# A change to a kernel

A Trainium2 kernel in Tile. Each change is traced through the code before it is run; then its result is given, and at the end why.

## The inputs

From the reference program:

~~~python
kernel_name = 'mk_flamingo_gated_d2_seqx_r4_308b7f'
~~~

The reference program's inputs, by name, type and shape:

~~~text
x: float32 [4, 512, 512]
ctx_1024: float32 [4, 512, 256]
fside_BxSx2_0: float32 [4, 512, 2]
g_xattn: float32 [2]
g_ffn: float32 [2]
L0_xattn_in_proj_w: float32 [512, 256]
L0_xattn_conv_w: float32 [512, 1, 4]
L0_xattn_conv_b: float32 [512]
L0_xattn_x_proj_w: float32 [48, 512]
L0_xattn_dt_proj_w: float32 [512, 16]
L0_xattn_dt_proj_b: float32 [512]
L0_xattn_A_log: float32 [512, 16]
L0_xattn_D: float32 [512]
L0_ffn_gate_w: float32 [512, 16]
L0_ffn_expert_bias: float32 [16]
L0_ffn_shared_gate_w: float32 [512, 256]
L0_ffn_shared_up_w: float32 [512, 256]
L0_ffn_shared_down_w: float32 [256, 512]
L0_ffn_experts_gate_up: float32 [16, 512, 512]
L0_ffn_experts_down: float32 [16, 256, 512]
L1_xattn_Wq: float32 [512, 512]
L1_xattn_Wkv: float32 [256, 1024]
L1_xattn_Wout: float32 [512, 512]
L1_xattn_bout: float32 [512]
L1_ffn_w1: float32 [2048, 512]
L1_ffn_w2: float32 [512, 2048]
~~~

## The kernel

This version passes the check below. Parts that the changes do not touch are left out, as marked.

~~~python
from contextlib import ExitStack
from itertools import chain
import numpy as np
import concourse.bass as bass
import concourse.tile as tile
from concourse import mybir
from concourse.bass import ds, ts
from concourse.masks import make_identity
from concourse._compat import with_exitstack
F32 = mybir.dt.float32
F32R = mybir.dt.float32r
BF16 = mybir.dt.bfloat16
F16 = mybir.dt.float16
I32 = mybir.dt.int32
AF = mybir.ActivationFunctionType
ALU = mybir.AluOpType
AX = mybir.AxisListType
PSUM = bass.MemoryType.PSUM
P = 128
B, L, D, DC = 4, 512, 512, 256
NT = L // P
NC = D // P
NST, NDT = 16, 16
NE, FE = 16, 256
NSLOT = 2 * B * L // P + NE - 1
NH, HD = 32, 16
FF = 2048
LN_EPS = 1e-5
BIT_EPS = 1e-5
MAGIC = 12582912.0
MAGIC16 = 12608640.0
TWO_PI = 6.283185307179586
# ... lines 33 to 35 left out
PI_IN = 3.1415925
@with_exitstack
def tile_gated_blocks(ctx: ExitStack, tc: tile.TileContext, a: dict, out: bass.AP, upto=None):
    nc = tc.nc
    V, S, T, G = nc.vector, nc.scalar, nc.tensor, nc.gpsimd
    keep = ctx.enter_context(tc.tile_pool(name="keep", bufs=1))
    small = ctx.enter_context(tc.tile_pool(name="small", bufs=3))
    xs = [keep.tile([P, NT, D], F32, name=f"x{b}", tag=f"x{b}") for b in range(B)]
    ident = keep.tile([P, P], F32, name="ident")
    make_identity(nc, ident)
    ones = keep.tile([P, P], F32, name="ones")
    G.memset(ones, 1.0)
    gates = keep.tile([P, 4], F32, name="gates")
    tg = keep.tile([P, 4], F32, name="tg")
    g_scan, g_att, g_moe, g_bit = (tg[:, i : i + 1] for i in range(4))
    w_gate = keep.tile([P, NC, NE], F32, name="w_gate")
    logits = keep.tile([P, B * NT, NE], F32, name="logits")
    xn_rows = nc.dram_tensor("xn_rows", (B * L, D), F32, kind="Internal").ap()
    q_cols = nc.dram_tensor("q_cols", (B, NC, 2, 2, P // 2, L), F32, kind="Internal").ap()
    k_cols = nc.dram_tensor("k_cols", (B, NC, 2, 2, P // 2, L), F32, kind="Internal").ap()
    v_rows = nc.dram_tensor("v_rows", (B * L, NH * 2 * HD), F32, kind="Internal").ap()
    y_rows = nc.dram_tensor("y_rows", (NSLOT * P, D), F32, kind="Internal").ap()
    b_rows = nc.dram_tensor("b_rows", (B, NST, L), F32, kind="Internal").ap()
    def iota(out_, pattern, base, step):
        G.iota(
            out_, pattern=pattern, base=base, channel_multiplier=step,
            allow_small_or_imprecise_dtypes=True,
        )
    def split(pool, src, shape, name, tags=None):
        tags = tags or (f"{name}h", f"{name}l")
        hi = pool.tile(shape, F32R, name=f"{name}h", tag=tags[0])
        lo = pool.tile(shape, F32R, name=f"{name}l", tag=tags[1])
        S.activation(hi, src, AF.Copy)
        V.tensor_tensor(lo, src, hi.bitcast(F32), ALU.subtract)
        return hi, lo
    def rsqrt(v, n, tag):
        r = small.tile([P, n], F32, tag=f"{tag}r", name=f"{tag}r")
        t = small.tile([P, n], F32, tag=f"{tag}t", name=f"{tag}t")
        S.activation(r, v, AF.Ln)
        S.activation(r, r, AF.Exp, scale=-0.5)
        V.tensor_tensor(t, r, r, ALU.mult)
        V.tensor_tensor(t, t, v, ALU.mult)
        V.tensor_scalar(t, t, -0.5, 1.5, ALU.mult, ALU.add)
        V.tensor_tensor(r, r, t, ALU.mult)
        return r
    STEP = 512
    wq_rows = nc.dram_tensor("wq_rows", (2, P, NC * FF), F16, kind="Internal").ap()
    wsc = keep.tile([P, 2], F32, name="wsc")
    wrms = keep.tile([P, 2], F32, name="wrms")
    def weight_chunk(i, j):
        src = a[("w1T", "w2T")[i]].rearrange("(k p) f -> p k f", p=P)
        k, f = divmod(j * STEP, src.shape[2])
        return src[:, k, ds(f, STEP)]
    def ternary_scales(pool, ps, tag):
        n = FF * D // P // STEP
        for i in range(2):
            sq = pool.tile([P, n // 2], F32, tag="sq", name="sq")
            for j in range(n // 2):
                raw = pool.tile([P, 2, STEP], F32, tag="raw", name="raw")
# ... lines 95 to 98 left out
            s1 = small.tile([P, 1], F32, tag="s1", name="s1")
            V.tensor_reduce(s1, sq, AX.X, ALU.add)
            pm = ps.tile([P, 1], F32, tag=tag, name="pm")
            T.matmul(pm, ones, s1, start=True, stop=True)
            ms = small.tile([P, 1], F32, tag="ms", name="ms")
# ... lines 104 to 107 left out
    def layernorm_stats(xb):
        mv = small.tile([P, NT, 2], F32, tag="mv", name="mv")
        for t in range(NT):
            st = small.tile([P, 6], F32, tag="st", name="st")
            V.bn_stats(st, xb[:, t, :])
            V.bn_aggr(mv[:, t, :], st)
        ve = small.tile([P, NT], F32, tag="ve", name="ve")
        V.tensor_scalar(ve, mv[:, :, 1], LN_EPS, None, ALU.add)
        return mv, rsqrt(ve, NT, "ln")
    mv_bit = keep.tile([P, B, NT, 2], F32, name="mv_bit")
    rs_bit = keep.tile([P, B, NT], F32, name="rs_bit")
    def normalized(pool, xb, t, mv, rs, tag="xn"):
        xn = pool.tile([P, D], F32, tag=tag, name=tag)
        V.tensor_scalar(xn, xb[:, t, :], mv[:, t, 0:1], rs[:, t : t + 1], ALU.subtract, ALU.mult)
        return xn
    with ExitStack() as ph:
        w = ph.enter_context(tc.tile_pool(name="scan_w", bufs=1))
        p1 = ph.enter_context(tc.tile_pool(name="scan1", bufs=1))
        p2 = ph.enter_context(tc.tile_pool(name="scan2", bufs=2))
        p3 = ph.enter_context(tc.tile_pool(name="scan3", bufs=3))
        p4 = ph.enter_context(tc.tile_pool(name="scan4", bufs=4))
        p6 = ph.enter_context(tc.tile_pool(name="scan6", bufs=6))
        ps_da = ph.enter_context(tc.tile_pool(name="ps_da", bufs=2, space=PSUM))
        ps_cb = ph.enter_context(tc.tile_pool(name="ps_cb", bufs=2, space=PSUM))
        ps_y = ph.enter_context(tc.tile_pool(name="ps_y", bufs=2, space=PSUM))
        ps_m = ph.enter_context(tc.tile_pool(name="ps_m", bufs=2, space=PSUM))
        NX = 96
        def load_context(b):
            raw = p1.tile([P, 2, L], F32, tag="raw", name="raw")
            nc.sync.dma_start(raw, a["ctxT"][:, ts(b, L)].rearrange("(k p) t -> p k t", p=P))
            return raw
        raw0 = load_context(0)
        w_in = w.tile([P, 2, D], F32, name="w_in")
        nc.scalar.dma_start(w_in, a["in_projT"].rearrange("(k p) e -> p k e", p=P))
        cw = w.tile([P, NC, 4], F32, name="cw")
        cb = w.tile([P, NC], F32, name="cb")
        w_x = w.tile([P, NC, NX], F32, name="w_x")
        w_dt = w.tile([NDT, D], F32, name="w_dt")
        dtb = w.tile([P, NC], F32, name="dtb")
        neg_a = w.tile([P, NC, NST], F32, name="neg_a")
        dd = w.tile([P, NC], F32, name="dd")
# ... lines 149 to 159 left out
        skip = w.tile([P, NC, P], F32, name="skip")
        for c in range(NC):
            G.tensor_scalar(skip[:, c, :], ident, dd[:, c : c + 1], 1.0, ALU.mult, ALU.mult)
        rows = w.tile([NX, NST, P], BF16, name="rows")
# ... lines 164 to 170 left out
        for i in range(2):
            cst = w.tile([NX, L], BF16, name=f"cst{i}", tag=f"cst{i}")
# ... lines 173 to 175 left out
        for i in range(1):
            pad = [w.tile([P, 2, L + 4], F32R, name=f"pad{i}{j}", tag=f"pad{i}{j}") for j in range(2)]
# ... lines 178 to 181 left out
        def in_order(one, two):
            tc.add_manual_dep(
                two.ins, one.ins.name,
                mybir.DependencyInfo(mybir.DependencyClass.NoSync, mybir.DependencyReason.DATA),
                reason="table order",
            )
        def log_exp_table(after):
            in_order(after, S.preload_act_table_set("natural_log_exp_and_others"))
        state = {}
        wk = []
        def input_projection(b, chi, clo, ups):
# ... lines 193 to 195 left out
            for c in range(NC):
                pin = ps_m.tile([P, L], F32, tag="m", name="pin")
# ... lines 198 to 225 left out
        def weigh_taps():
            for k in range(4):
                cwb = p2.tile([P, D], F32, tag="h", name="cwb")
                nc.sync.dma_start(cwb, a["conv_wT"][k].partition_broadcast(P))
                prod = p4.tile([P, 2, D], F32, tag="bb", name="prod")
                G.tensor_tensor(prod, w_in, cwb.unsqueeze(1).to_broadcast([P, 2, D]), ALU.mult)
                yield
                wk.append(split(w, prod, [P, 2, D], f"wk{k}"))
                yield
        def gate(b, zs):
            mv, rs = layernorm_stats(xs[b])
            yield
            for c in range(NC):
                xn = normalized(p2, xs[b], c, mv, rs)
                pt = ps_m.tile([P, NT, P], F32, tag="m", name="pt")
                for t in range(NT):
                    T.transpose(pt[:, t, :], xn[:, ts(t, P)], ident)
                last_gate[0] = S.activation(zs[:, c], pt, AF.Copy)
                yield
        def prepare(b):
# ... lines 246 to 250 left out
            ups = p2.tile([P, NC, L], F32, tag="u", name="u")
            zs = p2.tile([P, NC, NT, P], F32, tag="z", name="z")
# ... lines 253 to 262 left out
            px = ps_m.tile([P, L], F32, tag="m", name="px")
            for c in range(NC):
                T.matmul(px[:NX], w_x[:, c, :], ups[:, c, :], start=c == 0, stop=c == NC - 1)
            xb = p1.tile([64, L], F32, tag="xb", name="xb")
# ... lines 267 to 272 left out
            r1 = p1.tile([64, L], F32, tag="r1", name="r1")
# ... lines 274 to 280 left out
            for c in range(NC):
                pd = ps_m.tile([P, L], F32, tag="m", name="pd")
                T.matmul(pd, w_dt[:, ts(c, P)], xd, start=True, stop=True)
                e = p2.tile([P, L], F32, tag="e", name="e")
                S.activation(e, pd, AF.Abs, bias=dtb[:, c : c + 1])
                v = p6.tile([P, L], F32, tag="dt", name="dt")
                S.activation(v, pd, AF.Relu, bias=dtb[:, c : c + 1])
                S.activation(e, e, AF.Exp, scale=-1.0)
                d = p2.tile([P, L], F32, tag="d", name="d")
# ... lines 290 to 294 left out
                du = p6.tile([P, L], F32, tag="du", name="du")
# ... lines 296 to 304 left out
        def router(b):
# ... lines 306 to 311 left out
            lT = (ps_y if last else ps_m).tile([NE, NT, P], F32, tag="y" if last else "m", name="lT")
            for i in range(NT):
# ... lines 314 to 317 left out
                pt = pool.tile([P, NC, P], F32, tag=tag, name="pt")
                for c in range(NC):
                    T.transpose(pt[:, c, :], xn[:, ts(c, P)], ident)
                xT = p2.tile([P, NC, P], F32, tag="yz", name="xT")
# ... lines 322 to 327 left out
            lTs = p1.tile([NE, NT, P], F32, tag="r1", name="lTs")
            S.activation(lTs, lT, AF.Copy)
            pl = ps_m.tile([P, NT, NE], F32, tag="m", name="pl")
# ... lines 331 to 334 left out
        NG = 2
        DELAY = 8
        def scan(b, c, meanwhile):
            ups, dts, dus, cst, zs = state[b]
            y = ps_y.tile([P, NT, P], F32, tag="y", name="y")
# ... lines 340 to 344 left out
            for g in range(NST // NG):
                bb = p4.tile([P, NG, L], F32, tag="bb", name="bb")
                nc.sync.dma_start(bb, b_rows[b, ts(g, NG), :].partition_broadcast(P))
                dub = p3.tile([P, NG, L], F32, tag="dub", name="dub")
                G.tensor_tensor(dub, bb, dus[c].unsqueeze(1).to_broadcast([P, NG, L]), ALU.mult)
                for j in range(NG):
                    n = g * NG + j
                    pc = ps_cb.tile([P, L], F32, tag="cb", name="pc")
                    T.matmul(pc, rows[:, n, :], cst, start=True, stop=True)
                    da = ps_da.tile([P, L], F32, tag="da", name="da")
                    S.activation(da, dts[c], AF.Exp, scale=neg_a[:, c, n : n + 1])
                    h = p2.tile([P, L], F32, tag="h", name="h")
                    V.tensor_tensor_scan(h, da, dub[:, j, :], 0.0, ALU.mult, ALU.add)
                    hc = p2.tile([P, L], F32, tag="hc", name="hc")
                    V.tensor_tensor(hc, h, pc, ALU.mult)
                    for t in range(NT):
# ... lines 361 to 363 left out
                        )
                    next(meanwhile, None)
                if (b, c) >= (0, 2) and n % 2:
                    next(scales, None)
            yz = p2.tile([P, NT, P], F32, tag="yz", name="yz")
            V.scalar_tensor_tensor(yz, y, g_scan, zs[:, c], ALU.mult, ALU.mult)
# ... lines 370 to 372 left out
        first = prepare(0)
        while 0 not in state or not state[0][1]:
            next(first)
        for b in range(B):
            nxt = prepare(b + 1) if b + 1 < B else iter(())
            nxt = chain(first if b == 0 else router(b - 1), nxt)
            for c in range(NC):
                scan(b, c, nxt)
            for _ in nxt:
                pass
        for _ in router(B - 1):
            pass
    if upto == 0:
        for b in range(B):
# ... lines 387 to 389 left out
    with ExitStack() as ph:
        w = ph.enter_context(tc.tile_pool(name="moe_w", bufs=1))
        wr = ph.enter_context(tc.tile_pool(name="moe_raw", bufs=5))
        ws = ph.enter_context(tc.tile_pool(name="moe_split", bufs=2))
        p2 = ph.enter_context(tc.tile_pool(name="moe2", bufs=2))
        p3 = ph.enter_context(tc.tile_pool(name="moe3", bufs=3))
        ps_t = ph.enter_context(tc.tile_pool(name="ps_t", bufs=2, space=PSUM))
        ps_g = ph.enter_context(tc.tile_pool(name="ps_g", bufs=2, space=PSUM))
        ps_o = ph.enter_context(tc.tile_pool(name="ps_o", bufs=2, space=PSUM))
        ps_r = ph.enter_context(tc.tile_pool(name="ps_r", bufs=1, space=PSUM))
        NTT = B * NT
        ebias = w.tile([P, NE], F32, name="ebias")
        nc.sync.dma_start(ebias, a["expert_bias"].partition_broadcast(P))
        NGU, NDN = NC * 2 * FE, FE // P * D
        def split_weights(raw, ws=ws):
            parts = []
            for tag, r, step in (("gu", raw[0], 1024), ("dn", raw[1], 1024)):
                n = NGU if tag == "gu" else NDN
                hi = ws.tile([P, n], F32R, tag=f"{tag}h", name=f"{tag}h")
                lo = ws.tile([P, n], F32R, tag=f"{tag}l", name=f"{tag}l")
                for s in range(0, n, step):
                    s = ds(s, step)
                    S.activation(hi[:, s], r[:, s], AF.Copy)
                    eng = V if tag == "gu" else G
                    eng.tensor_tensor(lo[:, s], r[:, s], hi[:, s].bitcast(F32), ALU.subtract)
                parts.append((hi, lo))
            return parts
        def load_shared():
            raw = [
                wr.tile([P, n], F32, tag=f"raw{i}", name=f"raw{i}") for i, n in enumerate((NGU, NDN))
            ]
            gu = raw[0].rearrange("p (k f) -> p k f", k=NC)
            for i, n in enumerate(("shared_gate_w", "shared_up_w")):
                nc.sync.dma_start(gu[:, :, ts(i, FE)], a[n].rearrange("(k p) f -> p k f", p=P))
            nc.sync.dma_start(
                raw[1].rearrange("p (k d) -> p k d", k=FE // P),
                a["shared_down_w"].rearrange("(k p) d -> p k d", p=P),
            )
            return raw
        def load_expert(e):
            raw = [
                wr.tile([P, n], F32, tag=f"raw{i}", name=f"raw{i}") for i, n in enumerate((NGU, NDN))
            ]
            nc.sync.dma_start(
                raw[0].rearrange("p (k f) -> p k f", k=NC),
                a["experts_gate_up"][ds(e, 1)].rearrange("o (k p) f -> p (o k) f", p=P),
            )
            nc.sync.dma_start(
                raw[1].rearrange("p (k d) -> p k d", k=FE // P),
                a["experts_down"][ds(e, 1)].rearrange("o (k p) d -> p (o k) d", p=P),
            )
            return raw
        def split_transposed(src, n, tag):
            pt = ps_t.tile([P, n, P], F32, tag="t", name="pt")
            for c in range(n):
                T.transpose(pt[:, c, :], src[:, ts(c, P)], ident)
            hi = p2.tile([P, n, P], F32R, tag=f"{tag}h", name=f"{tag}h")
            lo = p2.tile([P, n, P], F32R, tag=f"{tag}l", name=f"{tag}l")
            S.activation(hi, pt, AF.Copy)
            V.tensor_tensor(lo, pt, hi.bitcast(F32), ALU.subtract)
            return hi, lo
        def product(po, xT, wt, width, n):
            terms = [(k, i, j) for k in range(n) for i, j in ((0, 0), (0, 1), (1, 0))]
            for m, (k, i, j) in enumerate(terms):
                T.matmul(
                    po, xT[i][:, k, :], wt[j][:, ts(k, width)],
                    start=m == 0, stop=m == len(terms) - 1,
                )
        def hidden(xT, wt):
            pg = ps_g.tile([P, 2 * FE], F32, tag="g", name="pg")
            product(pg, xT, wt, 2 * FE, NC)
            h = p2.tile([P, FE], F32, tag="h", name="h")
            S.activation(h, pg[:, :FE], AF.Silu)
            V.tensor_tensor(h, h, pg[:, FE:], ALU.mult)
            return h
        def down(hT, wt):
            po = ps_o.tile([P, D], F32, tag="o", name="po")
            product(po, hT, wt, D, FE // P)
            return po
        def output(j, hT, wt):
            po = down(hT, wt)
            if j < 0:
                t = j + NTT
                xt = xs[t // NT][:, t % NT, :]
                V.scalar_tensor_tensor(xt, po, g_moe, xt, ALU.mult, ALU.add)
                return
            yo = p2.tile([P, D], F32, tag="yo", name="yo")
            V.tensor_copy(yo, po)
            nc.sync.dma_start(y_rows[ts(j, P)], yo)
        NFIRST = 8
        NALWAYS = 40
        blank = w.tile([P, D], F32, name="blank")
        G.memset(blank, 0.0)
        nc.scalar.dma_start(
            y_rows[NALWAYS * P :, :].rearrange("(j p) d -> p j d", p=P),
            blank.unsqueeze(1).to_broadcast([P, NSLOT - NALWAYS, D]),
        )
        def rows_of(j):
            xg = p3.tile([P, D], F32, tag="xg", name="xg")
            if j < 0:
                nc.scalar.dma_start(xg, xn_rows[ts(j + NTT, P)])
            else:
                G.indirect_dma_start(
                    out=xg, out_offset=None, in_=xn_rows,
                    in_offset=bass.IndirectOffsetOnAxis(ap=plan["tok_i"][:, j : j + 1], axis=0),
                )
            return split_transposed(xg, NC, "xT")
        shared = split_weights(load_shared(), w)
        def weights_of(j):
            if j < 0:
                return shared
            e = j
            if j >= NE:
                e = nc.sync.value_load(
                    plan["owner_i"][0:1, j - NE : j - NE + 1], min_val=0, max_val=NE - 1
                )
            return split_weights(load_expert(e))
        late = None
        def run(j, xT, wt, following):
            nonlocal late
            h = hidden(xT, wt[0])
            xT = rows_of(following) if following is not None else None
            if late is not None:
                output(*late)
            late = (j, split_transposed(h, FE // P, "hT"), wt[1])
            return xT, weights_of(following) if following is not None else None
        def routing():
            shape = [P, NTT, NE]
            score = w.tile(shape, F32, name="score")
# ... lines 519 to 522 left out
            key = w.tile(shape, F32, name="key")
            V.tensor_tensor(key, score, ebias.unsqueeze(1).to_broadcast(shape), ALU.add)
            order = w.tile([P, NE], F32, name="order")
            iota(order, [[-1, NE]], NE, 0)
            order_b = order.unsqueeze(1).to_broadcast(shape)
            hit = w.tile(shape, F32, name="hit")
            hits = []
            best = w.tile([P, NTT], F32, name="best")
            best_b = best.unsqueeze(2).to_broadcast(shape)
            wts = keep.tile([P, 2, NTT], F32, name="wts")
            for i in range(2):
# ... lines 534 to 537 left out
                one = w.tile(shape, F32, name=f"hit{i}", tag=f"hit{i}")
# ... lines 539 to 542 left out
                V.tensor_reduce(wts[:, i, :], hit, AX.X, ALU.add)
                hits.append(one)
                yield
            V.tensor_tensor(best, wts[:, 0, :], wts[:, 1, :], ALU.add)
# ... lines 547 to 551 left out
            m16 = w.tile(shape, BF16, name="m16")
            V.tensor_tensor(m16, hits[0], hits[1], ALU.add)
            before = w.tile([P, P], BF16, name="before")
# ... lines 555 to 558 left out
            ones16 = w.tile([P, P], BF16, name="ones16")
            G.memset(ones16, 1.0)
            rank = ps_r.tile(shape, F32, tag="pr", name="rank")
# ... lines 562 to 569 left out
            cnt = ps_r.tile([P, NE], F32, tag="pc", name="cnt")
            for t in range(NTT):
                T.matmul(cnt, ones16, m16[:, t, :], start=t == 0, stop=t == NTT - 1)
            def floor_div(out_, in_, add):
                V.tensor_scalar(out_, in_, 1.0 / P, (add + 0.5) / P - 0.5, ALU.mult, ALU.add)
                V.tensor_scalar(out_, out_, MAGIC, MAGIC, ALU.add, ALU.subtract)
            tiles = w.tile([P, NE], F32, name="tiles")
            floor_div(tiles, cnt, -1)
            V.tensor_scalar(tiles, tiles, 0.0, None, ALU.max)
            ends = w.tile([P, NE], F32, name="ends")
            V.tensor_tensor_scan(ends, ones[:, :NE], tiles, 0.0, ALU.mult, ALU.add)
            NDYN = NSLOT - NE
            tile_no = w.tile([1, NDYN], F32, name="tile_no")
            iota(tile_no, [[1, NDYN]], 0, 0)
            past = w.tile([1, NDYN, NE], F32, name="past")
# ... lines 585 to 588 left out
            owner = w.tile([1, NDYN], F32, name="owner")
            V.tensor_reduce(owner, past, AX.X, ALU.add)
            owner_i = w.tile([1, NDYN], I32, name="owner_i")
            V.tensor_scalar(owner_i, owner, float(NE - 1), None, ALU.min)
            yield
            base = w.tile([P, NE], F32, name="base")
            iota(base, [[P, NE]], 0, 0)
            jump = w.tile([P, NE], F32, name="jump")
            V.tensor_tensor(jump, ends, tiles, ALU.subtract)
            V.tensor_scalar(jump, jump, float(P), float((NE - 1) * P), ALU.mult, ALU.add)
            V.tensor_tensor(jump, jump, base, ALU.subtract)
            slot = w.tile(shape, F32, name="slot")
            V.tensor_scalar(slot, rank, float(P), None, ALU.is_ge)
# ... lines 602 to 604 left out
            slots = w.tile([P, 2, NTT], F32, name="slots")
# ... lines 606 to 609 left out
            slots_i = keep.tile([P, 2, NTT], I32, name="slots_i")
            V.tensor_copy(slots_i, slots)
            hi_s = w.tile([P, 2, NTT], F32, name="hi_s")
            floor_div(hi_s, slots, 0)
            lo_s = w.tile([P, 2, NTT], F32, name="lo_s")
            V.scalar_tensor_tensor(lo_s, hi_s, -float(P), slots, ALU.mult, ALU.add)
            lane = w.tile([P, P], F32, name="lane")
            iota(lane, [[1, P]], 0, 0)
            token = w.tile([P, NTT], F32, name="token")
            iota(token, [[P, NTT]], 0, 1)
            ptok = ps_r.tile([P, NSLOT], F32, tag="pc", name="ptok")
            for t in range(NTT):
                if t % 4 == 0:
                    yield
                for i in range(2):
                    one_lo = p3.tile([P, P], F16, tag="one_lo", name="one_lo")
                    V.tensor_scalar(one_lo, lane, lo_s[:, i, t : t + 1], None, ALU.is_equal)
                    one_hi = p3.tile([P, NSLOT], F16, tag="one_hi", name="one_hi")
# ... lines 628 to 634 left out
            tok_i = w.tile([P, NSLOT], I32, name="tok_i")
            V.tensor_copy(tok_i, ptok)
            n_tiles_i = w.tile([1, 1], I32, name="n_tiles_i")
            V.tensor_copy(n_tiles_i, ends[0:1, NE - 1 : NE])
            plan.update(n_tiles_i=n_tiles_i, owner_i=owner_i, tok_i=tok_i, slots_i=slots_i, wts=wts)
        def sequence(tiles, steps=iter(())):
            nonlocal late
            nxt = rows_of(tiles[0]), weights_of(tiles[0])
            for i, j in enumerate(tiles):
                if j == 0:
                    for _ in steps:
                        pass
                nxt = run(j, *nxt, tiles[i + 1] if i + 1 < len(tiles) else None)
                for _ in range(2):
                    next(steps, None)
            output(*late)
            late = None
        first = list(range(-NTT, -NTT + NFIRST))
        rest = list(range(-NTT + NFIRST, 0))
        tiles = list(first)
        for j in range(NALWAYS):
            tiles.append(j)
            if j % 3 == 2 and rest:
                tiles.append(rest.pop(0))
        sequence(tiles + rest, routing())
        n_tiles = nc.values_load(plan["n_tiles_i"], min_val=0, max_val=NSLOT - NE)
        with tc.If(n_tiles > NALWAYS - NE):
            sequence(list(range(NALWAYS, NSLOT)))
    mid = ctx.enter_context(ExitStack())
    after = mid.enter_context(tc.tile_pool(name="moe_after", bufs=4))
    def combine(b):
        for i in range(NT):
            t = b * NT + i
            xt = xs[b][:, i, :]
            for i in range(2):
                yg = after.tile([P, D], F32, tag="yg", name="yg")
                G.indirect_dma_start(
                    out=yg, out_offset=None, in_=y_rows,
                    in_offset=bass.IndirectOffsetOnAxis(ap=plan["slots_i"][:, i, t : t + 1], axis=0),
                )
                V.scalar_tensor_tensor(xt, yg, plan["wts"][:, i, t : t + 1], xt, ALU.mult, ALU.add)
# ... lines 676 to 681 left out
    with ExitStack() as ph:
        w = ph.enter_context(tc.tile_pool(name="prj_w", bufs=1))
        p2 = ph.enter_context(tc.tile_pool(name="prj2", bufs=2))
        p3 = ph.enter_context(tc.tile_pool(name="prj3", bufs=3))
        ps_t = ph.enter_context(tc.tile_pool(name="ps_t", bufs=4, space=PSUM))
        ps_q = ph.enter_context(tc.tile_pool(name="ps_q", bufs=4, space=PSUM))
        def load_split(name, k, n):
            parts = [w.tile([P, k, n], F32R, name=f"{name}{i}") for i in range(2)]
            for c in range(k):
                raw = p2.tile([P, 1024], F32, tag="raw", name="raw")
                nc.sync.dma_start(raw[:, :n], a[name][ts(c, P), :])
                S.activation(parts[0][:, c, :], raw[:, :n], AF.Copy)
                V.tensor_tensor(
                    parts[1][:, c, :], raw[:, :n], parts[0][:, c, :].bitcast(F32), ALU.subtract
                )
            return parts
        pos = w.tile([P, B * NT, 2], F32, name="pos")
# ... lines 699 to 701 left out
        NA = HD // 2
        NP = NH // NC // 2
        ang = w.tile([P, B * NT, 2, NA // 2], F32, name="ang")
# ... lines 705 to 708 left out
        for turn in (0.25, 0.0):
            turns = w.tile([P, B * NT * NA], F32, tag="turns", name="turns")
            V.tensor_scalar(turns, flat, 1.0 / TWO_PI, turn, ALU.mult, ALU.add)
            V.tensor_scalar(turns, turns, MAGIC, MAGIC, ALU.add, ALU.subtract)
            rest = w.tile([P, B * NT * NA], F32, tag="rest", name="rest")
# ... lines 714 to 718 left out
            tr = w.tile([P, B * NT, NA, 2], F32, name=f"trig{len(trig)}", tag=f"trig{len(trig)}")
# ... lines 720 to 725 left out
        for i in range(2):
            tq = w.tile([P, B * NT, HD], F32, name=f"trig_q{i}")
            V.tensor_scalar(tq, trig[i], HD ** -0.5, None, ALU.mult)
            trig_q.append(tq)
        def rotated(pq, t, cs):
            hs = [P, NH // NP, HD, NP]
            parts = []
            for i in range(2):
                pr = p3.tile([P, D], F32, tag=f"rot{i}", name=f"rot{i}")
# ... lines 735 to 741 left out
            rot = p3.tile([P, D], F32, tag="rot", name="rot")
# ... lines 743 to 746 left out
        def transposed(src, hi, lo):
            pt = ps_t.tile([P, NC, P], F32, tag="t", name="pt")
            for c in range(NC):
                T.transpose(pt[:, c, :], src[:, ts(c, P)], ident)
            S.activation(hi, pt, AF.Copy)
            V.tensor_tensor(lo, pt, hi.bitcast(F32), ALU.subtract)
        def project(xT, wt, n, cols):
            pq = ps_q.tile([P, D], F32, tag="q", name="pq")
            terms = [(k, i, j) for k in range(n) for i, j in ((0, 0), (0, 1), (1, 0))]
            for m, (k, i, j) in enumerate(terms):
                T.matmul(
                    pq, xT(i, k), wt[j][:, k, cols], start=m == 0, stop=m == len(terms) - 1
                )
            return pq
        vps = []
        for i in range(2):
            vp = w.tile([P, NH, 2 * HD], F32, name=f"vp{i}", tag=f"vp{i}")
            G.memset(vp, 1.0)
            vps.append(vp)
        def finish(b, t, pq, stack, cols, cs):
            transposed(rotated(pq, b * NT + t, cs), *(s[:, :, ts(t, P)] for s in stack))
            if t == NT - 1:
                for i in range(2):
                    for par in range(2):
                        nc.sync.dma_start(
                            cols[b, :, par, i].rearrange("c p t -> p c t"),
                            stack[i][ts(par, P // 2)].bitcast(F32),
                        )
        def stacks():
            return [p2.tile([P, NC, L], F32R, tag=f"st{i}", name=f"st{i}") for i in range(2)]
        late = None
        for b in range(B):
            combine(b)
            raw = p2.tile([P, 2, L], F32, tag="raw", name="rawc")
# ... lines 781 to 792 left out
        def flipped(b, t, mv, rs):
            xT = [p3.tile([P, NC, P], F32R, tag=f"xT{i}", name=f"xT{i}") for i in range(2)]
            transposed(normalized(p3, xs[b], t, mv, rs), *xT)
            return xT
        tiles = [(b, t) for b in range(B) for t in range(NT)]
# ... lines 798 to 813 left out
    def ternary(pool):
        for i in range(2):
            for j in range(FF * D // P // STEP):
                raw = pool.tile([P, STEP], F32, tag="traw", name="traw")
                nc.gpsimd.dma_start(raw, weight_chunk(i, j))
                G.tensor_scalar(raw, raw, wrms[:, i : i + 1], MAGIC, ALU.mult, ALU.add)
                G.tensor_scalar(raw, raw, MAGIC + 1.0, MAGIC - 1.0, ALU.min, ALU.max)
                wq = pool.tile([P, STEP], F16, tag="twq", name="twq")
                G.tensor_scalar(wq, raw, -MAGIC, 1.0, ALU.add, ALU.mult)
                nc.gpsimd.dma_start(wq_rows[i, :, ts(j, STEP)], wq)
                yield
    with ExitStack() as ph:
        w = ph.enter_context(tc.tile_pool(name="att_w", bufs=1))
        p1 = ph.enter_context(tc.tile_pool(name="att1", bufs=1))
        p2 = ph.enter_context(tc.tile_pool(name="att2", bufs=2))
        p3 = ph.enter_context(tc.tile_pool(name="att3", bufs=3))
        p8 = ph.enter_context(tc.tile_pool(name="att8", bufs=8))
        ps_a = ph.enter_context(tc.tile_pool(name="ps_a", bufs=2, space=PSUM))
        ps_b = ph.enter_context(tc.tile_pool(name="ps_b", bufs=3, space=PSUM))
        ps_v = ph.enter_context(tc.tile_pool(name="ps_v", bufs=1, space=PSUM))
        def product(*args, **kw):
            tc.keep_in_program_order(T.matmul(*args, **kw))
        def flip(dst, src):
            tc.keep_in_program_order(T.transpose(dst, src, ident))
        HQ = NH // NC
        FLIP = 1
        NP = HQ // 2
        NR = 3 * HD
        AUG = slice(2 * NR, 2 * NR + 2 * HQ)
        kbufs = [w.tile([P, 2, NP, L], F32R, name=f"kq{i}") for i in range(3)]
        qbufs = [w.tile([P, NP, L], F32R, name=f"qq{i}") for i in range(3)]
        pick = w.tile([P, 2, NP], F32, name="pick")
# ... lines 846 to 849 left out
        for kb, eng in zip(kbufs, (V, G, G)):
# ... lines 851 to 853 left out
        for kb in kbufs:
            src = pick[AUG].unsqueeze(3).to_broadcast([2 * HQ, 2, NP, L])
            S.activation(kb[AUG], src, AF.Copy)
        w_o = [w.tile([P, NC, D], F32R, name=f"w_o{i}") for i in range(2)]
        bo = w.tile([1, D], F32, name="bo")
        one = w.tile([1, P], F32R, name="one")
        def output_weights():
            for c in range(NC):
                raw = p2.tile([P, D], F32, tag="avs", name="raw")
                nc.sync.dma_start(raw, a["Wout"][ts(c, P), :])
                S.activation(w_o[0][:, c, :], raw, AF.Copy)
                V.tensor_tensor(w_o[1][:, c, :], raw, w_o[0][:, c, :].bitcast(F32), ALU.subtract)
            nc.sync.dma_start(bo, a["bout"].unsqueeze(0))
            V.tensor_copy(one, ones[0:1, :])
            return split(w, bo, [1, D], "bo")
        def load_heads(n):
# ... lines 870 to 877 left out
            vt = p3.tile([P, NT, HQ, 2 * HD], F32, tag="v", name="vt")
# ... lines 879 to 883 left out
        def in_parts(nm):
            parts = p2.tile([P, NT, 2, 4], F32, tag="nmp", name="nmp")
            hi = p2.tile([P, NT, 4], F32R, tag="nmh", name="nmh")
            V.tensor_copy(hi, nm)
            V.tensor_copy(parts[:, :, 0, :], hi.bitcast(F32))
            V.tensor_tensor(parts[:, :, 1, :], nm, hi.bitcast(F32), ALU.subtract)
            return parts
        def to_queries(qt, g, parts):
            pm = ps_a.tile([HQ, NT, P], F32, tag="s", name="pm")
            for t in range(NT):
                flip(pm[:, t, :], parts[:, t].rearrange("p i h -> p (i h)"))
            rows = p2.tile([HQ, NT, P], F32R, tag="nmr", name="nmr")
            S.activation(rows, pm, AF.Copy)
            flat = rows.rearrange("r t p -> r (t p)").bitcast(F32)
            nc.sync.dma_start(
                qt[ds(2 * NR + g * HQ, HQ)].bitcast(F32), flat.unsqueeze(1).to_broadcast([HQ, NP, L])
            )
        def all_maxima():
            late = None
            for n in range(N):
                kt, qt, _ = heads[n]
                for g in range(2):
                    nm = p2.tile([P, NT, 4], F32, tag="nm", name="nm")
                    for i in range(2 * NT):
                        t, m = divmod(i, 2)
                        sc = ps_a.tile([P, 2, L], F32, tag="s", name="sc")
# ... lines 910 to 925 left out
        def normalise(n, g, avs):
            b, q = divmod(n, NC)
            pt = ps_b.tile([P, NT, 4, 2 * HD], F32, tag="st", name="pt")
            for t in range(NT):
                flip(pt[:, t].rearrange("p j d -> p (j d)"), avs[:, ts(t, P)])
            rec = p2.tile([P, NT, 4], F32, tag="rec", name="rec")
            V.reciprocal(rec, pt[:, :, :, HD])
            if (q, g) == (0, 0):
                att[b] = p2.tile([P, NT, D], F32, tag="att", name="att")
# ... lines 935 to 940 left out
        def output(b, t):
            pt = ps_b.tile([P, NC, P], F32, tag="st", name="pt")
            for c in range(NC):
                flip(pt[:, c, :], att[b][:, t, ts(c, P)])
            aT = [p2.tile([P, NC, P], F32R, tag=f"aT{i}", name=f"aT{i}") for i in range(2)]
            S.activation(aT[0], pt, AF.Copy)
            V.tensor_tensor(aT[1], pt, aT[0].bitcast(F32), ALU.subtract)
            yield
            po = ps_b.tile([P, D], F32, tag="st", name="po")
            terms = [(k, i, j) for k in range(NC) for i, j in ((0, 0), (0, 1), (1, 0))]
            for m, (k, i, j) in enumerate(terms):
                product(po, aT[i][:, k, :], w_o[j][:, k, :], start=m == 0, stop=False)
                if m % 3 == 2:
                    yield
            for i in range(2):
                product(po, one, bo_hl[i], start=False, stop=i == 1)
            xt = xs[b][:, t, :]
            V.scalar_tensor_tensor(xt, po, g_att, xt, ALU.mult, ALU.add)
            if t == NT - 1:
                mv, rs = layernorm_stats(xs[b])
                V.tensor_copy(mv_bit[:, b], mv)
                V.tensor_copy(rs_bit[:, b], rs)
        def finish(n, g, av):
            avs = p2.tile([P, L], F32, tag="avs", name="avs")
            S.activation(avs, av, AF.Copy)
            tasks.insert(0, iter([lambda: normalise(n, g, avs)]))
            b, q = divmod(n, NC)
            if (q, g) == (NC - 1, HQ // 4 - 1):
                tasks.extend(output(b, t) for t in range(NT))
        def advance():
            while tasks:
                step = next(tasks[0], tasks)
                if step is tasks:
                    tasks.pop(0)
                    continue
                if step is not None:
                    step()
                return
        def all_values():
            late = None
            av = None
            def weigh(n, g, k, prs):
                nonlocal av
                vt = heads[n][2]
                if k == 0:
                    av = ps_v.tile([P, L], F32, tag="av", name="av")
                for j in range(4):
                    product(
                        av[ts(j, 32), :], vt[:, k, g * 4 + j, :], prs[j],
                        start=k == 0, stop=k == NT - 1,
                    )
                if k == NT - 1:
                    finish(n, g, av)
            for n in range(N):
                kt, qt, _ = heads[n]
                for g in range(HQ // 4):
                    ends = slice(0, 2 * NR + (g + 1) * HQ)
                    for k in range(NT):
                        prs = []
                        for j in range(4):
                            n2, par = divmod(g * 4 + j, 2)
                            st = ps_b.tile([P, L], F32, tag="st", name="st")
# ... lines 1003 to 1005 left out
                            pr = p8.tile([P, L], F32, tag="pr", name="pr")
# ... lines 1007 to 1017 left out
        N = B * NC
        heads = {n: load_heads(n) for n in range(3)}
        bo_hl = output_weights()
        LEAD = NT * NP // 2 + 6
# ... lines 1022 to 1024 left out
        for _ in range(LEAD):
            next(ahead)
        for i, _ in enumerate(all_values()):
# ... lines 1028 to 1031 left out
        for _ in bitw:
# ... lines 1033 to 1039 left out
    with ExitStack() as ph:
        w = ph.enter_context(tc.tile_pool(name="bit_w", bufs=1))
        p2 = ph.enter_context(tc.tile_pool(name="bit2", bufs=2))
        p3 = ph.enter_context(tc.tile_pool(name="bit3", bufs=3))
        p6 = ph.enter_context(tc.tile_pool(name="bit6", bufs=6))
        ps_h = ph.enter_context(tc.tile_pool(name="ps_h", bufs=4, space=PSUM))
        ps_t = ph.enter_context(tc.tile_pool(name="ps_t2", bufs=2, space=PSUM))
        ps_o = ph.enter_context(tc.tile_pool(name="ps_o2", bufs=2, space=PSUM))
        wq1 = w.tile([P, NC, FF], F16, name="wq1")
        wq2 = w.tile([P, FF // P, D], F16, name="wq2")
# ... lines 1050 to 1053 left out
        magic = w.tile([P, 1], F32, name="magic")
        V.memset(magic, MAGIC16)
        idh = w.tile([P, P], F16, name="idh")
        V.tensor_copy(idh, ident)
        def product(*args, **kw):
            tc.keep_in_program_order(T.matmul(*args, **kw))
        def scales(parts, i):
            am = p3.tile([P, 1], F32, tag=f"am{i}", name="am")
# ... lines 1062 to 1066 left out
            sc = p3.tile([P, 1], F32, tag=f"sc{i}", name="sc")
            V.reciprocal(sc, am)
            V.tensor_scalar(sc, sc, 127.0, None, ALU.mult)
            back = p3.tile([P, 1], F32, tag=f"back{i}", name="back")
# ... lines 1071 to 1076 left out
        def flip(src, g):
            halves = src.bitcast(F16).rearrange("p (n two) -> p n two", two=2)[:, :, 0]
            pt = ps_t.tile([P, 4, P], F16, tag="t", name="pt")
            for j in range(4):
                tc.keep_in_program_order(T.transpose(pt[:, j, :], halves[:, ts(4 * g + j, P)], idh))
            qT = p6.tile([P, 4, P], F16, tag="qT", name="qT")
            V.tensor_scalar(qT, pt, -1152.0, None, ALU.add)
            return qT
        def entry(b, t):
            xn = normalized(p3, xs[b], t, mv_bit[:, b], rs_bit[:, b])
            am = p3.tile([P, 1], F32, tag="ax", name="ax")
            V.tensor_reduce(am, xn, AX.X, ALU.max, apply_absolute_value=True)
            sc, back = scales(am, 0)
            S.activation(xn, xn, AF.Identity, bias=magic, scale=sc)
            return xn, back
        NF = FF // 512
        def first(qT, back):
            h = p2.tile([P, FF], F32, tag="h", name="h")
            am = p2.tile([P, NF], F32, tag="ah", name="ah")
            for f in range(NF):
                pp = ps_h.tile([P, 512], F32, tag="h", name="pp")
# ... lines 1098 to 1105 left out
        def second(b, t, h, back, following):
            po = ps_o.tile([P, D], F32, tag="o", name="po")
# ... lines 1108 to 1116 left out
            yo = p3.tile([P, D], F32, tag="yo", name="yo")
# ... lines 1118 to 1120 left out
        tiles = [(b, t) for b in range(B) for t in range(NT)]
        xn, back = entry(*tiles[0])
        qT = flip(xn, 0)
        late = None
# ... lines 1125 to 1138 left out
    def cols(m, n):
        return m.reshape(n, P, -1).transpose(1, 0, 2)
    def col(v):
        return v.reshape(NC, P).T
    def paired(m):
        return m.reshape(-1, NC, NH // NC // 2, 2, HD).transpose(0, 1, 3, 4, 2).reshape(-1, D)
# ... lines 1145 to 1177 left out
def kernel(**inputs):
# ... lines 1179 to 1183 left out
    for name, m in host.items():
        m = np.ascontiguousarray(m)
        arrays[f"in_{name}"] = m
        args[name] = nc.dram_tensor(
            f"in_{name}", m.shape, mybir.dt.from_np(m.dtype), kind="ExternalInput"
        ).ap()
    out = nc.dram_tensor("out_0", (B, L, D), F32, kind="ExternalOutput").ap()
# ... lines 1191 to 1195 left out
~~~

## The check

Each version is built for the chip and then run in the instruction-level simulator with its race detector on. The run must end, and the outputs must be finite and agree with the reference within bounds. A version can fail by a data race, a semaphore race, a deadlock, NaN or inf, wrong values, a read of memory that it has not written, or a refusal by the build. The simulator fills memory that was never written with NaN and refuses most reads of bytes that still belong to an earlier tile. Tile gives a tile its slot at its first write; tiles of one tag take their slots in the order in which the code first writes them, while other ready work may be reordered; a deadlock over slots is found when the kernel is built.

## Change 1, to the kernel above

~~~diff
--- before.py
+++ after.py
@@ -401,19 +401,15 @@
         ebias = w.tile([P, NE], F32, name="ebias")
         nc.sync.dma_start(ebias, a["expert_bias"].partition_broadcast(P))
         NGU, NDN = NC * 2 * FE, FE // P * D
-        def split_weights(raw, ws=ws):
-            parts = []
-            for tag, r, step in (("gu", raw[0], 1024), ("dn", raw[1], 1024)):
-                n = NGU if tag == "gu" else NDN
-                hi = ws.tile([P, n], F32R, tag=f"{tag}h", name=f"{tag}h")
-                lo = ws.tile([P, n], F32R, tag=f"{tag}l", name=f"{tag}l")
-                for s in range(0, n, step):
-                    s = ds(s, step)
-                    S.activation(hi[:, s], r[:, s], AF.Copy)
-                    eng = V if tag == "gu" else G
-                    eng.tensor_tensor(lo[:, s], r[:, s], hi[:, s].bitcast(F32), ALU.subtract)
-                parts.append((hi, lo))
-            return parts
+        def split_weights(raw, i, pool=ws):
+            tag, n, eng = (("gu", NGU, V), ("dn", NDN, G))[i]
+            hi = pool.tile([P, n], F32R, tag=f"{tag}h", name=f"{tag}h")
+            lo = pool.tile([P, n], F32R, tag=f"{tag}l", name=f"{tag}l")
+            for s in range(0, n, 1024):
+                s = ds(s, 1024)
+                S.activation(hi[:, s], raw[:, s], AF.Copy)
+                eng.tensor_tensor(lo[:, s], raw[:, s], hi[:, s].bitcast(F32), ALU.subtract)
+            return hi, lo
         def load_shared():
             raw = [
                 wr.tile([P, n], F32, tag=f"raw{i}", name=f"raw{i}") for i, n in enumerate((NGU, NDN))
@@ -442,18 +438,21 @@
         def split_transposed(src, n, tag):
             pt = ps_t.tile([P, n, P], F32, tag="t", name="pt")
             for c in range(n):
-                T.transpose(pt[:, c, :], src[:, ts(c, P)], ident)
-            hi = p2.tile([P, n, P], F32R, tag=f"{tag}h", name=f"{tag}h")
-            lo = p2.tile([P, n, P], F32R, tag=f"{tag}l", name=f"{tag}l")
+                tc.keep_in_program_order(T.transpose(pt[:, c, :], src[:, ts(c, P)], ident))
+            pool = p3 if tag == "xT" else p2
+            hi = pool.tile([P, n, P], F32R, tag=f"{tag}h", name=f"{tag}h")
+            lo = pool.tile([P, n, P], F32R, tag=f"{tag}l", name=f"{tag}l")
             S.activation(hi, pt, AF.Copy)
             V.tensor_tensor(lo, pt, hi.bitcast(F32), ALU.subtract)
             return hi, lo
         def product(po, xT, wt, width, n):
             terms = [(k, i, j) for k in range(n) for i, j in ((0, 0), (0, 1), (1, 0))]
             for m, (k, i, j) in enumerate(terms):
-                T.matmul(
-                    po, xT[i][:, k, :], wt[j][:, ts(k, width)],
-                    start=m == 0, stop=m == len(terms) - 1,
+                tc.keep_in_program_order(
+                    T.matmul(
+                        po, xT[i][:, k, :], wt[j][:, ts(k, width)],
+                        start=m == 0, stop=m == len(terms) - 1,
+                    )
                 )
         def hidden(xT, wt):
             pg = ps_g.tile([P, 2 * FE], F32, tag="g", name="pg")
@@ -477,6 +476,7 @@
             V.tensor_copy(yo, po)
             nc.sync.dma_start(y_rows[ts(j, P)], yo)
         NFIRST = 8
+        NSTEPS = 2
         NALWAYS = 40
         blank = w.tile([P, D], F32, name="blank")
         G.memset(blank, 0.0)
@@ -494,25 +494,45 @@
                     in_offset=bass.IndirectOffsetOnAxis(ap=plan["tok_i"][:, j : j + 1], axis=0),
                 )
             return split_transposed(xg, NC, "xT")
-        shared = split_weights(load_shared(), w)
+        raw = load_shared()
+        shared = [split_weights(raw[i], i, w) for i in range(2)]
         def weights_of(j):
             if j < 0:
-                return shared
+                return None
             e = j
             if j >= NE:
                 e = nc.sync.value_load(
                     plan["owner_i"][0:1, j - NE : j - NE + 1], min_val=0, max_val=NE - 1
                 )
-            return split_weights(load_expert(e))
-        late = None
-        def run(j, xT, wt, following):
-            nonlocal late
-            h = hidden(xT, wt[0])
-            xT = rows_of(following) if following is not None else None
-            if late is not None:
-                output(*late)
-            late = (j, split_transposed(h, FE // P, "hT"), wt[1])
-            return xT, weights_of(following) if following is not None else None
+            return load_expert(e)
+        def sequence(tiles, steps=iter(())):
+            def rows(j):
+                if j >= 0:
+                    for _ in steps:
+                        pass
+                return rows_of(j)
+            def weights(i, w):
+                return shared[w] if raw[i] is None else split_weights(raw[i][w], w)
+            n = len(tiles)
+            xT = {i: rows(tiles[i]) for i in range(2)}
+            raw, gu, dn, h, hT = {0: weights_of(tiles[0])}, {}, {}, {}, {}
+            gu[0] = weights(0, 0)
+            for i in range(n + 2):
+                if i < n:
+                    h[i] = hidden(xT.pop(i), gu.pop(i))
+                if i - 1 in h:
+                    hT[i - 1] = split_transposed(h.pop(i - 1), FE // P, "hT")
+                if i + 2 < n:
+                    xT[i + 2] = rows(tiles[i + 2])
+                if i >= 2:
+                    output(tiles[i - 2], hT.pop(i - 2), dn.pop(i - 2))
+                if i + 1 < n:
+                    raw[i + 1] = weights_of(tiles[i + 1])
+                    gu[i + 1] = weights(i + 1, 0)
+                if i < n:
+                    dn[i] = weights(i, 1)
+                for _ in range(NSTEPS):
+                    next(steps, None)
         def routing():
             shape = [P, NTT, NE]
             score = w.tile(shape, F32, name="score")
@@ -637,18 +657,6 @@
             n_tiles_i = w.tile([1, 1], I32, name="n_tiles_i")
             V.tensor_copy(n_tiles_i, ends[0:1, NE - 1 : NE])
             plan.update(n_tiles_i=n_tiles_i, owner_i=owner_i, tok_i=tok_i, slots_i=slots_i, wts=wts)
-        def sequence(tiles, steps=iter(())):
-            nonlocal late
-            nxt = rows_of(tiles[0]), weights_of(tiles[0])
-            for i, j in enumerate(tiles):
-                if j == 0:
-                    for _ in steps:
-                        pass
-                nxt = run(j, *nxt, tiles[i + 1] if i + 1 < len(tiles) else None)
-                for _ in range(2):
-                    next(steps, None)
-            output(*late)
-            late = None
         first = list(range(-NTT, -NTT + NFIRST))
         rest = list(range(-NTT + NFIRST, 0))
         tiles = list(first)
~~~

### Trace

1. The hunks, in order.
 - `split_weights(raw, i, pool=ws)` now splits one matrix per call: tags guh, gul, dnh, dnl in `ws` (2 slots) or `w`.
 - `split_transposed` wraps the transposes in `keep_in_program_order` and moves tags xTh and xTl from `p2` (2 slots) to `p3` (3 slots). hTh and hTl stay in `p2`.
 - `product` wraps its matmuls in the same way.
 - `NSTEPS = 2` is added.
 - `shared` becomes a list of two splits, `weights_of` returns raw tiles or None, and `run` and `late` go. A new `sequence` runs rows two tiles ahead and output two tiles behind.
 - The old `sequence` after `routing` is removed.

2. Names. `raw, gu, dn, h, hT = ...` makes `raw` local to `sequence`, and `weights` closes over that local one. Its parameter `w` hides the pool `w`, but the pool is not used there: `split_weights(raw[i][w], w)` passes the matrix index and takes pool `ws` by default. `shared[w]` is a pair (hi, lo), which is what `product` indexes as `wt[j]`. The projection phase sets its own `late = None`, so removing this one strands no printed reader.

3. First trips. Before the loop, xT[0] and xT[1] are made, raw[0] is None for tile -16, and gu[0] is `shared[0]`. Trip 0: hidden 0, rows 2, raw[1], gu[1], dn[0]. Trip 1: hidden 1, hT[0], rows 3, gu[2], dn[1]. Trip 2: hidden 2, hT[1], rows 4, output 0 pops hT[0] and dn[0]. Every key is set before its pop.

4. Is `plan` filled before use? `first` has eight shared tiles, so tile 0 is at index 8. `rows(tiles[8])` runs on trip 6; the `next(steps, None)` calls of trips 0 to 5 have by then exhausted `steps`, which ends with `plan.update(...)`, and `if j >= 0` would drain anything left. Only then does `rows_of` read `plan["tok_i"]`. `weights_of` reads `owner_i` only for j >= 16, later still. The second sequence starts at tile 40 after the first is complete; its default empty iterator is harmless.

5. The last trips. With n = 56 in the first sequence, trip 56 makes hT[55] and outputs 54; trip 57 finds no h[56] and outputs 55. For n = 7 the same holds with 6 and 5. No tile is lost or used twice.

6. Slots in a middle trip i. xT[i+1] and xT[i+2] are live, with xT[i] just consumed: three slots serve. h[i] is allocated before h[i-1] is read, needing two; `p2` has two. hT[i-1] is written before hT[i-2] is read, again two. gu[i+1] follows the reads of gu[i]. dn[i] is made after output i-2, leaving dn[i-1] and dn[i]: two slots. Raw pairs have five slots and in code order at most two are live. No release waits on an instruction that the code places behind the new allocation, so the kept TensorE order closes no printed cycle.

7. PSUM. ps_t, ps_g and ps_o take two banks each and `ps_r` has tags pr and pc with one each: eight in all, unchanged. The routing matmuls are not wrapped in `keep_in_program_order` but use the separate ps_r banks, so a `start` in ps_g does not clear their bits; the Trainium skill on PSUM confines the clearing to the bank and quadrants of the output.

8. Operands. VectorE still handles the gu differences and GpSimd the dn ones, the latter between SBUF tiles only. The PSUM reads in `split_transposed` stay on ScalarE and VectorE. Nothing new is illegal by engine.

9. Space. Moving xT costs 3 × 2 × 2048 = 12288 bytes in `p3` against 8192 dropped from `p2`: growth 4096. Does it fit? Per partition, with 32-byte padding:
 - `keep`: x0 to x3 32768; ident and ones 1024; gates and tg 64; w_gate 256; logits 1024; wsc and wrms 64; mv_bit and rs_bit 192; wts and slots_i 256. Total 35648.
 - `small`: seven printed tags × 32 × 3 = 672.
 - `moe_w`: shared splits 24576, blank 2048, ebias 64; score, key, hit, hit0, hit1, slot 6144; m16 512, before and ones16 512, past 1984, lane 512; order, best, tiles, ends, base, jump, token 448; tile_no, owner, owner_i 384; slots, hi_s, lo_s 384; tok_i 192, n_tiles_i 32. Total 37792.
 - `moe_raw`: 5 × (8192 + 4096) = 61440.
 - `moe_split`: 2 × 24576 = 49152.
 - `moe2` after: h 2048, hT pair 4096, yo 4096 = 10240.
 - `moe3` after: xg 6144, one_lo 768, one_hi 288, xT pair 12288 = 19488.

10. The sum: 35648 + 672 + 37792 + 61440 + 49152 + 10240 + 19488 = 214432 bytes. The Trainium skill's SBUF page gives 224 KiB active less 16 KiB of DMA scratch, about 208 KiB, or 212992 bytes. The sum is over by 1440. Before the change it is 210336, which fits with 2656 spare. The growth of 4096 therefore crosses the line.

11. Can these pools share bytes? `keep` and `small` live for the whole kernel, and all the `moe` pools are open together in one `ExitStack`. Each tag holds its own slots up to the end of its pool. The scan phase gives a cross-check: its printed tiles come to about 212.4 thousand bytes, still under 212992, so that passing phase does not contradict the limit. Left-out lines of routing and scales can only add tiles to the sum, not remove any. A left-out setting in `kernel` for the scratch size cannot be excluded.

12. Forecast: the pipeline's order, names and slots hold in the printed lines. The riskiest change is the third slot for xTh and xTl in `p3`, with nothing given up elsewhere: the moe phase should need 214432 bytes per partition against about 212992, and the build should refuse for space before any instruction runs.

Verdict before the run: the build refuses it (chance of passing: 27 in 100).

### Result

The version was refused by the build.

~~~text
ValueError: Not enough space for pool "moe3" with 19.03125 kb per partition, max_allocated=0 in MemoryType.SB. There was 17.28125 kb per partition left
  Pool allocated at kernel.py:395
  line 1200, in kernel: tile_gated_blocks(tc, args, out)
~~~

## Trying a fix

Steps 9 and 10 found this: "moe3" needs 19.03125 kb, exactly the 19488 bytes of step 9, with 17.28125 kb left, short by 1792 bytes where step 10 counted 1440. Dropping one of five `moe_raw` slots frees 12288 and keeps the three xT slots.

~~~diff
--- before.py
+++ after.py
@@ -390,5 +390,5 @@
     with ExitStack() as ph:
         w = ph.enter_context(tc.tile_pool(name="moe_w", bufs=1))
-        wr = ph.enter_context(tc.tile_pool(name="moe_raw", bufs=5))
+        wr = ph.enter_context(tc.tile_pool(name="moe_raw", bufs=4))
         ws = ph.enter_context(tc.tile_pool(name="moe_split", bufs=2))
         p2 = ph.enter_context(tc.tile_pool(name="moe2", bufs=2))
~~~

`moe3` then finds 17696 + 12288 = 29984 bytes for its 19488, leaving 10496. Trip i writes raw[i+1] while raw[i][1] still awaits its split, so two raw pairs are live and four slots close no cycle. What remains is a fault in the new `sequence` or its kept TensorE order that the refusal hid; the trace found none, so a pass is likely. Chance of passing: 87 in 100.

The patched version passed the check.

The pass confirms that the space is enough and that the new `sequence`, with four slots in `moe_raw`, builds and runs in the simulator; the patched version was not run on a chip. The patch cures the fault for the check, adds no order by hand, and gives up one slot of load-ahead for raw weights. Moving xg from `p3` to `p2` would free 6144 − 4096 = 2048 bytes, also enough by the count, but no run tested it.

## Why change 1 failed

The deciding rule, that all pools open together must fit in a partition, comes from the message and the code. The line `pool = p3 if tag == "xT" else p2` takes 8192 bytes out of `moe2` and puts 12288 into `moe3`. Before the change `moe3` needed 7200 and would have found 17696 − 8192 = 9504, so 2304 spare bytes protected these lines.

On a chip. The build refuses this version, so no program exists and nothing reaches a chip.

The trace in hindsight. The cause was right, decided by steps 9 and 10; the other printed pool sums recount correctly.

Step 10: "The sum is over by 1440" is right for the printed tiles against 212992 but false as the shortage, as the try noted. "2656 spare" is false too: it was 2304. Both differ by 352 bytes; likely tiles on left-out lines, such as those of `routing` or `ternary_scales`, if the limit is 212992, which the message does not print. Step 12's need of 214432 is then too low as well.

Step 11 leaned on left-out lines in the right direction, and its doubt about a left-out scratch setting changed nothing: whatever the limit, `moe3` found too little left. Steps 6 and 7, on slots and PSUM, could not be tested by the refusal. The pass of the patched version agrees with them, though it tests them only together and with four raw slots in place of step 6's five.

To carry over. When a change adds bytes to a pool, by a new tag, a larger tile or more slots, add up every pool open at that point per partition in bytes, and treat left-out tiles as able only to raise the sum.
